# A change to a kernel

A Trainium2 kernel in raw Bass. Each change is traced through the code before it is run; then its result is given, and at the end why.

## The inputs

The reference program's inputs, by name, type and shape:

~~~text
x: float32 [1, 2048, 256]
ctx_1024: float32 [1, 1601, 256]
g_xattn: float32 [1]
g_ffn: float32 [1]
L0_xattn_Wq: float32 [256, 32]
L0_xattn_bq: float32 [32]
L0_xattn_Wk: float32 [256, 32]
L0_xattn_bk: float32 [32]
L0_xattn_Wv: float32 [256, 32]
L0_xattn_bv: float32 [32]
L0_xattn_Wo: float32 [32, 256]
L0_xattn_bo: float32 [256]
L0_ffn_router_w: float32 [256, 8]
L0_ffn_router_b: float32 [8]
L0_ffn_w1: float32 [8, 256, 1024]
L0_ffn_b1: float32 [8, 1024]
L0_ffn_w2: float32 [8, 1024, 256]
L0_ffn_b2: float32 [8, 256]
~~~

## The kernel

This version passes the check below. Parts that the changes do not touch are left out, as marked.

~~~python
from contextlib import ExitStack
import numpy as np
import concourse.bass as bass
from concourse import mybir
F32 = mybir.dt.float32
F32R = mybir.dt.float32r
BF16 = mybir.dt.bfloat16
F16 = mybir.dt.float16
I32 = mybir.dt.int32
U32 = mybir.dt.uint32
ALU = mybir.AluOpType
ACT = mybir.ActivationFunctionType
AX = mybir.AxisListType
P = 128
S = 2048
D = 256
KEYS = 1601
NH = 8
HD = 4
E = 8
TOPK = 512
FF = 1024
EPS = 1e-5
SCALE = 1.0 / np.sqrt(np.float32(D / NH))
QT = S // P
NC = 4
CT = QT // NC
CW = CT * P
NKT = -(-KEYS // P)
FULLKT = KEYS // P
KREST = KEYS - FULLKT * P
HG = 4
NG = NH // HG
KB = [(0, 512), (512, 512), (1024, 512), (1536, KREST)]
NKB = len(KB) * NG
MAXW = 401
MAXSTEP = 400
HALVES = CT * HG * 2
KROW_M = 24
BITS = 30
BIG = 4096.0
KD = D // P
NF = FF // P
NT = TOPK // P
C_ID, C_SEL, C_LOW, C_GRP = 0, 128, 256, 384
C_MASK = 512
C_HEAD = 517
C_PT = 521
C_ONE = C_PT + 2 * QT
C_ALL = C_ONE + 128
C_IOTA = C_ALL
C_END = C_IOTA + TOPK
def constants():
    c = np.zeros((P, C_END), np.float32)
    r = np.arange(P)
    c[:, C_ID:C_ID + P] = np.eye(P)
    c[:, C_SEL:C_SEL + P] = (r[:, None] == 32 * (r[None, :] // 32) + HD)
    c[:, C_LOW:C_LOW + P] = r[:, None] < r[None, :]
    c[:, C_GRP:C_GRP + P] = (r[:, None] // QT) == (r[None, :] // QT)
    part = (r % 32) // HD
    q_part = np.array([0, 0, 1, 1, 0, 2, 0, 0])[part]
    k_part = np.array([0, 1, 0, 1, 2, 0, 0, 0])[part]
    c[:, C_MASK + 0] = -1.0 * (q_part >= 1)
    c[:, C_MASK + 1] = -1.0 * (q_part >= 2)
    c[:, C_MASK + 2] = -1.0 * (k_part >= 1)
    c[:, C_MASK + 3] = -1.0 * (k_part >= 2)
    c[:, C_MASK + 4] = (r % 32 == KROW_M) | (r % 32 == KROW_M + 1)
    for hh in range(HG):
        c[:, C_HEAD + hh] = r // 32 == hh
    c[:, C_PT:C_PT + 2 * QT:2] = r[:, None]
    c[:, C_PT + 1:C_PT + 2 * QT:2] = np.arange(QT)[None, :]
    c[:, C_ONE:C_ONE + P] = 1.0
    c[:, C_IOTA:] = np.arange(TOPK)[None, :]
    bits = np.broadcast_to((1 << np.arange(BITS - 1, -1, -1)).astype(np.int32), (P, BITS))
    return c, np.ascontiguousarray(bits)
def build(nc, x, ctxt, g_x, g_f, Wq, bq, Wk, bk, Wv, bv, Wo, bo, rw, rb, w1, b1, w2, b2, cf, cbits, out, x2d):
    x_v = x.rearrange("o (p t) d -> (o p) t d", t=QT)
    out_v = out.rearrange("o (p t) d -> (o p) t d", t=QT)
    out_rows = out.rearrange("o s d -> (o s) d")
# ... lines 80 to 84 left out
    with es:
        def sb(name, shape, dt=F32):
            return es.enter_context(nc.sbuf_tensor(name, shape, dt))
        def sem(name):
            return es.enter_context(nc.semaphore(name))
        cst = sb("cst", [P, C_END])
        bits = sb("bits", [P, BITS], I32)
        ident = cst[:, C_ID:C_ID + P]
        ident_bf = sb("ident_bf", [P, P], BF16)
        low_bf = sb("low_bf", [P, P], BF16)
        grp_bf = sb("grp_bf", [P, P], BF16)
# ... lines 96 to 103 left out
        w2raw = sb("w2raw", [P, NF, D])
        w1h = sb("w1h", [P, KD, FF], F32R)
        w1l = sb("w1l", [P, KD, FF], F32R)
        w2h = sb("w2h", [P, NF, D], F32R)
        w2l = sb("w2l", [P, NF, D], F32R)
        arena = ExitStack()
        def ar(name, shape, dt=F32):
            return arena.enter_context(nc.sbuf_tensor(name, shape, dt))
# ... lines 112 to 149 left out
        with nc.sbuf_tensor("ctx_sb", [P, NKT, D], F32) as ctx_sb, nc.sbuf_tensor("ctxT", [P, KD, KEYS], F32) as ctxT:
# ... lines 151 to 156 left out
        toks = sb("toks", [P, NT, D])
# ... lines 158 to 160 left out
        h1h = sb("h1h", [P, NF, TOPK], F32R)
# ... lines 162 to 167 left out
        rsum = sb("rsum", [P, QT])
        score = sb("score", [P, E, QT])
        scoreT = sb("scoreT", [P, P])
        ge = sb("ge", [P, P])
        cand = sb("cand", [P, 1], I32)
        thr = sb("thr", [P, 1], I32)
        met = sb("met", [P, 1])
        cnt = sb("cnt", [P, 1], BF16)
        dthr = sb("dthr", [P, P])
        gteq = sb("gteq", [P, 2, E * QT], BF16)
        onesw = sb("onesw", [P, 2 * E * QT])
# ... lines 179 to 188 left out
        gall = sb("gall", [P, E, NT])
        idx_new = sb("idx_new", [P, NT], U32)
        idx_get = sb("idx_get", [P, NT], U32)
        idx_put = sb("idx_put", [P, NT], U32)
        ps = es.enter_context(nc.psum_tensor("ps", [P, 8, 512], F32))
        PV, JOB = 6, 7
        job = ps[:, JOB, :]
        s_cst, s_wts, s_gate, s_rwts, s_b1, s_b2 = [sem(n) for n in ("consts_in", "weights_in", "gates_in", "router_in", "b1_in", "b2_in")]
# ... lines 197 to 214 left out
        s_dve = sem("vector_chain")
        s_rd, s_re, s_sct, s_cnt, s_tot, s_dthr, s_thrb, s_gteq, s_rank, s_pos = [sem(n) for n in (
            "router_shifted", "router_exp", "score_transposed", "tile_counts", "expert_counts", "threshold_diag",
            "threshold_spread", "above_and_equal", "ranks", "positions")]
        s_score = sem("router_scores")
        s_oh, s_sl, s_slt, s_idx, s_idxt = [sem(n) for n in ("onehots", "slots", "slots_taken", "indices", "indices_taken")]
        s_ip, s_ig = sem("put_indices"), sem("get_indices")
        s_gat, s_tr, s_th, s_tl = sem("rows_gathered"), sem("rows_transposed"), sem("rows_high"), sem("rows_low")
        s_w1in, s_w2in, s_w1h, s_w1l, s_w2h, s_w2l = [sem(n) for n in ("w1_in", "w2_in", "w1_high", "w1_low", "w2_high", "w2_low")]
        s_W1, s_hf, s_hh, s_hl = sem("up_done"), sem("h_ready"), sem("h_high"), sem("h_low")
        s_W2, s_bi, s_eo, s_put = sem("down_done"), sem("b2_added"), sem("expert_out"), sem("rows_added")
        block = es.enter_context(nc.Block())
        def kt_rows(kt):
            return P if kt < FULLKT else KREST
        def at_least(eng, s, n):
            if isinstance(n, int) and n <= 0:
                return
            eng.wait_ge(s, n)
        def apart(eng, s, n):
            at_least(eng, s, n)
            if not isinstance(n, int):
                eng.nop(nofuse=True)
        MS = NKT - 2
        def halves_of(kt):
            return range(HALVES * min(kt, MS) // MS, HALVES * min(kt + 1, MS) // MS)
        @block.sync
        def _(sp):
            sp.sem_inc(s_x2st, 16)
            sp.dma_start(cst[:, :], cf).then_inc(s_cst, 16)
            for j in range(3):
                sp.dma_start(ctx_sb[:, 4 * j:4 * j + 4, :], ctx_v[:, 4 * j:4 * j + 4, :]).then_inc(s_ctx[j], 16)
            sp.dma_start(ctx_sb[0:KREST, FULLKT, :], ctxt[0, FULLKT * P:KEYS, :]).then_inc(s_ctx[3], 16)
            for t, w in ((wk_sb, Wk), (wq_sb, Wq), (wv_sb, Wv)):
                sp.dma_start(t[:, :, :], w.rearrange("(k p) n -> p k n", p=P)).then_inc(s_wts, 16)
            for j, b in enumerate((bq, bk, bv)):
                sp.dma_start(bias_sb[0:1, 32 * j:32 * j + 32], b.rearrange("(o n) -> o n", o=1)).then_inc(s_wts, 16)
            for c in range(NC):
                sp.dma_start(xs[:, CT * c:CT * c + CT, :], x_v[:, CT * c:CT * c + CT, :]).then_inc(s_x[c], 16)
            for j, g in enumerate((g_x, g_f)):
                sp.dma_start(gates[:, j:j + 1], g.partition_broadcast(P)).then_inc(s_gate, 16)
            sp.dma_start(bob[:, :], bo.partition_broadcast(P)).then_inc(s_gate, 16)
            sp.wait_ge(s_zero, 1)
            for h in range(NH):
                hh = h % HG
                sp.dma_start(wo_r[32 * hh:32 * hh + HD, h // HG, :], Wo[HD * h:HD * h + HD, :]).then_inc(s_rwts, 16)
            sp.dma_start(rw_sb[:, :, :], rw.rearrange("(k p) e -> p k e", p=P)).then_inc(s_rwts, 16)
            sp.dma_start(rb_sb[:, :], rb.rearrange("(e o) -> e o", o=1)).then_inc(s_rwts, 16)
            sp.dma_start(bits[:, :], cbits).then_inc(s_rwts, 16)
            sp.dma_start(b1_sb[:, :], b1.rearrange("e (f p) -> (e f) p", p=P)).then_inc(s_b1, 16)
            sp.dma_start(b2b[:, :, :], b2.rearrange("e h -> (e h)").partition_broadcast(P)).then_inc(s_b2, 16)
            sp.dma_start(w1raw[:, :, :], w1_v[:, 0, :, :]).then_inc(s_w1in, 16)
            sp.dma_start(w2raw[:, :, :], w2_v[:, 0, :, :]).then_inc(s_w2in, 16)
            with sp.Fori(0, NC) as c:
                sp.wait_ge(s_x1, 2 * c + 2)
                sp.dma_start(out_v[:, bass.ts(c, CT), :], xs[:, bass.ts(c, CT), :]).then_inc(s_out1, 16)
                sp.wait_ge(s_x2, c + 1)
                sp.dma_start(x2_v[:, bass.ts(c, CT), :], x2[:, :, :]).then_inc(s_x2st, 16)
            with sp.Fori(1, E) as e:
                sp.wait_ge(s_w1h, e)
                sp.wait_ge(s_w1l, e)
                sp.dma_start(w1raw[:, :, :], w1_v[:, bass.ds(e, 1), :, :]).then_inc(s_w1in, 16)
                sp.wait_ge(s_w2h, e)
                sp.wait_ge(s_w2l, e)
                sp.dma_start(w2raw[:, :, :], w2_v[:, bass.ds(e, 1), :, :]).then_inc(s_w2in, 16)
            sp.wait_ge(s_out1, 16 * NC)
            sp.wait_ge(s_x2st, 16 * (NC + 1))
            sp.wait_ge(s_put, 16 * NT * E)
        @block.gpsimd
        def _(pool):
# ... lines 284 to 286 left out
            nc.gpsimd.memset(wkr[:, :, :, :], 0.0)
            nc.gpsimd.memset(bqkr[:, :, :], 0.0).then_inc(s_zero, 1)
            nc.gpsimd.memset(mparts[:, :, :, :], 0.0).then_inc(s_zero, 1)
            nc.gpsimd.memset(vp[:, :, :, :, :], 0.0).then_inc(s_zero, 1)
            def rstd(c, mv, rs, s_mv, s_ve, s_rs):
                apart(pool, s_mv, c + 1)
                nc.gpsimd.tensor_scalar(rs[:, :], mv[:, :, 1], EPS, None, ALU.add).then_inc(s_ve, 1)
                apart(pool, s_ve, c + 1)
                nc.gpsimd.tensor_tensor(rs[:, :], rs[:, :], mhalfp[:, :], ALU.pow).then_inc(s_rs, 1)
            def add_bo(c):
                apart(pool, s_xn, c + 1)
                nc.gpsimd.tensor_tensor(xs[:, bass.ts(c, CT), :], xs[:, bass.ts(c, CT), :],
                                        bob[:, :].unsqueeze(1).to_broadcast([P, CT, D]), ALU.add).then_inc(s_xb, 1)
            rstd(0, mv1, rstd1, s_mv1, s_ve1, s_rs1)
            pool.wait_ge(s_bob, 1)
            add_bo(0)
            def chunk(i, last, first):
                if not last:
                    rstd(i + 1, mv1, rstd1, s_mv1, s_ve1, s_rs1)
                    add_bo(i + 1)
                if not first:
                    rstd(i - 1, mv2, rstd2, s_mv2, s_ve2, s_rs2)
# ... lines 309 to 312 left out
            rstd(NC - 1, mv2, rstd2, s_mv2, s_ve2, s_rs2)
            def w1_low(e):
                pool.wait_ge(s_w1h, e + 1)
                nc.gpsimd.tensor_tensor(w1l[:, :, :], w1raw[:, :, :], w1h[:, :, :].bitcast(F32), ALU.subtract).then_inc(s_w1l, 1)
            def w2_low(e):
                pool.wait_ge(s_w2h, e + 1)
                nc.gpsimd.tensor_tensor(w2l[:, :, :], w2raw[:, :, :], w2h[:, :, :].bitcast(F32), ALU.subtract).then_inc(s_w2l, 1)
            def gather(e):
                pool.wait_ge(s_idx, e + 1)
                nc.gpsimd.tensor_copy(idx_get[:, :], idx_new[:, :]).then_inc(s_ig, 1)
                pool.wait_ge(s_ig, e + 1)
                for t in range(NT):
                    nc.gpsimd.indirect_dma_start(
                        out=toks[:, t, :], out_offset=None, in_=x2d,
                        in_offset=bass.IndirectOffsetOnAxis(ap=idx_get[:, t:t + 1], axis=0)).then_inc(s_gat, 16)
            def scatter(e):
                for t in range(NT):
                    apart(pool, s_eo, NT * e + t + 1)
                    nc.gpsimd.indirect_dma_start(
                        out=out_rows, out_offset=bass.IndirectOffsetOnAxis(ap=idx_put[:, t:t + 1], axis=0),
                        in_=eo[:, t, :], in_offset=None, compute_op=ALU.add).then_inc(s_put, 16)
            w1_low(0)
            pool.wait_ge(s_x2st, 16 * (NC + 1))
            gather(0)
            w2_low(0)
            pool.wait_ge(s_out1, 16 * NC)
            def expert(e):
                pool.wait_ge(s_idx, e + 2)
                at_least(pool, s_put, 16 * NT * e)
                apart(pool, s_gat, 16 * NT * (e + 1))
                nc.gpsimd.tensor_copy(idx_put[:, :], idx_get[:, :]).then_inc(s_ip, 1)
                apart(pool, s_ip, e + 1)
                nc.gpsimd.tensor_copy(idx_get[:, :], idx_new[:, :]).then_inc(s_ig, 1)
                pool.wait_ge(s_ig, e + 2)
                apart(pool, s_tr, KD * (e + 1))
                for t in range(NT):
                    nc.gpsimd.indirect_dma_start(
                        out=toks[:, t, :], out_offset=None, in_=x2d,
                        in_offset=bass.IndirectOffsetOnAxis(ap=idx_get[:, t:t + 1], axis=0)).then_inc(s_gat, 16)
                w1_low(e + 1)
                scatter(e)
                w2_low(e + 1)
            expert(0)
            with pool.Fori(1, E - 1) as e:
                expert(e)
            pool.wait_ge(s_put, 16 * NT * (E - 1))
            nc.gpsimd.tensor_copy(idx_put[:, :], idx_get[:, :]).then_inc(s_ip, 1)
            pool.wait_ge(s_ip, E)
            scatter(E - 1)
        @block.scalar
        def _(act):
            act.wait_ge(s_gate, 48)
            nc.scalar.activation(tg[:, :], gates[:, :], ACT.Tanh).then_inc(s_tg, 1)
            def take(dst, src, s):
                return nc.scalar.activation(dst, src, ACT.Copy).then_inc(s, 1)
            def qk_bias(n, g, w, col, bank, s_ready, cnt_ready):
                act.wait_ge(s_ready, cnt_ready)
                at_least(act, s_rows, n - 1)
                nc.scalar.activation(xf[:, g, 0:w], ps[:, bank, 0:w], ACT.Identity,
                                     bias=biasqk[:, col:col + 1]).then_inc(s_xf, 1)
            for j in range(4):
                for k in range(KD):
# ... lines 375 to 383 left out
            def take_T(c):
                for k in range(KD):
                    act.wait_ge(s_T, KD * c + k + 1)
                    take(xnT[:, k, :], job, s_Tt)
# ... lines 388 to 390 left out
            def exps(c, g, kt, i0):
                w = kt_rows(kt)
                step = NKT * (2 * c + g) + kt
                par = (NKT * g + kt) % 2
                for hh in range(HG):
                    act.wait_ge(s_sc, HG * step + hh + 1)
                    if hh == 0:
                        at_least(act, s_pv, step - 1)
                    nc.scalar.activation(probs[0:w, par, hh, :], ps[0:w, hh % 2, :], ACT.Exp,
                                         scale=float(SCALE)).then_inc(s_ex, 1)
            def take_o(u, g):
                act.wait_ge(s_pv, NKT * (u + 1))
                take(osb[:, g, :], ps[:, PV, :], s_o)
            def take_X(c):
                for k in range(KD):
                    act.wait_ge(s_X, KD * c + k + 1)
                    take(x2T[:, k, :], job, s_Xt)
            def take_R(c):
                act.wait_ge(s_R, c + 1)
                nc.scalar.activation(lgT[:, :], ps[0:E, JOB, :], ACT.Identity, bias=rb_sb[:, :]).then_inc(s_lgT, 1)
# ... lines 411 to 436 left out
            take_o(2 * NC - 1, 1)
            def w1_high(e):
                act.wait_ge(s_w1in, 16 * (e + 1))
                take(w1h[:, :, :], w1raw[:, :, :], s_w1h)
            def w2_high(e):
                act.wait_ge(s_w2in, 16 * (e + 1))
                take(w2h[:, :, :], w2raw[:, :, :], s_w2h)
            take_X(NC - 1)
            take_R(NC - 1)
            act.wait_ge(s_rd, 1)
            nc.scalar.activation(rex[:, :, :], rex[:, :, :], ACT.Exp).then_inc(s_re, 1)
            w1_high(0)
            w2_high(0)
            def rows_high(e):
                for k in range(KD):
                    act.wait_ge(s_tr, KD * e + k + 1)
                    take(tokh[:, k, :], ps[:, 1 + k, :], s_th)
            rows_high(0)
            def expert(e, more):
                for f in range(NF):
                    n = NF * e + f
                    bank = 3 + f % 2
                    act.wait_ge(s_W1, n + 1)
                    at_least(act, s_hl, n - 1)
                    bias = b1T[:, bass.ds(n, 1)]
                    nc.scalar.activation(hf[:, f % 2, :], ps[:, bank, :], ACT.Relu, bias=bias).then_inc(s_hf, 1)
                    nc.scalar.activation(h1h[:, f, :], ps[:, bank, :], ACT.Relu, bias=bias).then_inc(s_hh, 1)
                    if f == 1:
                        if not (isinstance(e, int) and e == 0):
                            w2_high(e)
                if more:
                    rows_high(e + 1)
                    w1_high(e + 1)
                for t in range(NT):
                    n = NT * e + t
                    act.wait_ge(s_bi, n + 1)
                    if t == 0:
                        at_least(act, s_put, 16 * NT * e)
                    nc.scalar.activation(eo[:, t, :], biased[:, t % 2, :], ACT.Copy,
                                         scale=gall[:, bass.ds(e, 1), t]).then_inc(s_eo, 1)
            expert(0, True)
            with act.Fori(1, E - 1) as e:
# ... lines 479 to 481 left out
        def _(dve):
            chain = [0]
            def link(ins):
                chain[0] += 1
                ins.then_inc(s_dve, 1)
                dve.wait_ge(s_dve, chain[0])
            dve.wait_ge(s_cst, 16)
            nc.vector.tensor_copy(ident_bf[:, :], ident)
# ... lines 490 to 511 left out
            def ln_stats(c, src, st, mv, s_st, s_mv):
                for t in range(CT):
                    last = nc.vector.bn_stats(st[:, t, :], src(t))
                last.then_inc(s_st, 1)
                apart(dve, s_st, c + 1)
                for t in range(CT):
                    last = nc.vector.bn_aggr(mv[:, t, :], st[:, t, :])
                last.then_inc(s_mv, 1)
            def ln_apply(c, src, dst, mv, rs, s_rs, s_done):
                dve.wait_ge(s_rs, c + 1)
                for t in range(CT):
                    last = nc.vector.tensor_scalar(dst[:, t, :], src(t), mv[:, t, 0:1], rs[:, t:t + 1], ALU.subtract, ALU.mult)
                last.then_inc(s_done, 1)
            def xs_tile(c):
                return lambda t: xs[:, bass.ds(CT * c + t, 1), :]
            def ln1_stats(c):
                ln_stats(c, xs_tile(c), stats1, mv1, s_st1, s_mv1)
            def ln1_apply(c):
                at_least(dve, s_T, KD * c)
                ln_apply(c, xs_tile(c), xn, mv1, rstd1, s_rs1, s_xn)
            def ln2_stats(c):
                apart(dve, s_x1, 2 * c + 2)
                ln_stats(c, xs_tile(c), stats2, mv2, s_st2, s_mv2)
            def ln2_apply(c):
                dve.wait_ge(s_x2st, 16 * (c + 1))
                ln_apply(c, xs_tile(c), x2, mv2, rstd2, s_rs2, s_x2)
            def split(n, half, w, mask, dst):
                dve.wait_ge(s_xf, n + 1)
                src = xf[:, half, 0:w]
                nc.vector.tensor_copy(c1[:, 0:w], src).then_inc(s_c1, 1)
                dve.wait_ge(s_c1, n + 1)
                nc.vector.scalar_tensor_tensor(t1[:, 0:w], c1[:, 0:w], cst[:, C_MASK + mask:C_MASK + mask + 1], src,
                                               ALU.mult, ALU.add).then_inc(s_t1, 1)
                dve.wait_ge(s_t1, n + 1)
                nc.vector.tensor_copy(c2[:, 0:w], t1[:, 0:w]).then_inc(s_c2, 1)
                dve.wait_ge(s_c2, n + 1)
                nc.vector.scalar_tensor_tensor(dst, c2[:, 0:w], cst[:, C_MASK + mask + 1:C_MASK + mask + 2], t1[:, 0:w],
                                               ALU.mult, ALU.add).then_inc(s_rows, 1)
# ... lines 550 to 566 left out
            def max_half(u, j):
                dve.wait_ge(s_mm, HALVES * u + j + 1)
                b = 2 + 2 * (j % 2)
                nc.vector.tensor_reduce(mhalf[:, j:j + 1], ps[:, b:b + 2, 0:MAXW], AX.XY, ALU.max).then_inc(s_mr, 1)
            def max_parts(u):
                dve.wait_ge(s_mr, HALVES * (u + 1))
                nc.vector.tensor_reduce(nmax[:, :], mhalf[:, :].rearrange("p (n h) -> p n h", h=2), AX.X, ALU.max,
                                        negate=True).then_inc(s_nm, 1)
                dve.wait_ge(s_nm, u + 1)
                at_least(dve, s_mpl, u)
                nm = nmax[:, :].rearrange("p (t h) -> p t h", h=HG)
                nc.vector.tensor_copy(mparts[:, :, :, KROW_M], nm).then_inc(s_mhi, 1)
                dve.wait_ge(s_mhi, u + 1)
                nc.vector.tensor_tensor(mparts[:, :, :, KROW_M + 1], nm, mparts[:, :, :, KROW_M], ALU.subtract).then_inc(s_mp, 1)
            def q_full(u, c, g):
                dve.wait_ge(s_mpl, u + 1)
                at_least(dve, s_sc, HG * NKT * (u - 1))
                nc.vector.tensor_tensor(qfull[:, g, :], job, qrows[:, g, bass.ts(c, CW)], ALU.add).then_inc(s_qf, 1)
            def normalise(u, c, g):
                dve.wait_ge(s_S, u + 1)
                nc.vector.reciprocal(rec[:, :], job).then_inc(s_rec, 1)
                dve.wait_ge(s_rec, u + 1)
                nc.vector.tensor_tensor(onT[:, g, :], osb[:, g, :], rec[:, :], ALU.mult).then_inc(s_on, 1)
            def residual(c, j):
                dve.wait_ge(s_W, 2 * c + j + 1)
                dve.wait_ge(s_xb, c + 1)
                rows = xs[:, bass.ds(CT * c + 2 * j, 2), :]
                nc.vector.scalar_tensor_tensor(rows, job.rearrange("p (t d) -> p t d", t=2), tg[:, 0:1], rows,
                                               ALU.mult, ALU.add).then_inc(s_x1, 1)
            def take_L(c):
                dve.wait_ge(s_L, c + 1)
                nc.vector.tensor_copy(lg[:, bass.ts(c, CT), :], job[:, 0:CT * E].rearrange("p (t e) -> p t e", e=E)).then_inc(s_lg, 1)
# ... lines 599 to 653 left out
            dve.wait_ge(s_b1p, 1)
            nc.vector.tensor_copy(b1T[:, :], ps[:, 2, 0:E * NF]).then_inc(s_b1t, 1)
            take_L(c)
            dve.wait_ge(s_lg, NC)
# ... lines 658 to 660 left out
            nc.vector.tensor_tensor(rex[:, :, :], lg[:, :, :], rmax[:, :].unsqueeze(2).to_broadcast([P, QT, E]),
                                    ALU.subtract).then_inc(s_rd, 1)
            nc.vector.memset(thr[:, :], 0)
            nc.vector.memset(onesw[:, :], 1.0)
            nc.vector.tensor_copy(dat[:, :, :, 0:2], cst[:, C_PT:C_PT + 2 * QT].rearrange("p (t j) -> p t j", j=2)
                                  .unsqueeze(1).to_broadcast([P, E, QT, 2]))
            dve.wait_ge(s_re, 1)
            link(nc.vector.tensor_reduce(rsum[:, :], rex[:, :, :], AX.X, ALU.add))
            link(nc.vector.reciprocal(rsum[:, :], rsum[:, :]))
            nc.vector.tensor_tensor(score[:, :, :], rex[:, :, :].rearrange("p t e -> p e t"),
                                    rsum[:, :].unsqueeze(1).to_broadcast([P, E, QT]), ALU.mult).then_inc(s_score, 1)
            dve.wait_ge(s_sct, 1)
            link(nc.vector.tensor_copy(scoreT[:, :], ps[:, 0, 0:P]))
            base = chain[0]
            with dve.Fori(0, BITS) as b:
                nc.vector.tensor_tensor(cand[:, :], thr[:, :], bits[:, bass.ds(b, 1)], ALU.bitwise_or).then_inc(s_dve, 1)
                dve.wait_ge(s_dve, base + 3 * b + 1)
                nc.vector.tensor_scalar(ge[:, :], scoreT[:, :], cand[:, :].bitcast(F32), None, ALU.is_ge, ALU.add,
                                        accum_out=cnt[:, :]).then_inc(s_cnt, 1)
                dve.wait_ge(s_tot, b + 1)
                nc.vector.scalar_tensor_tensor(met[:, :], ps[:, 1, 0:1], float(TOPK), cand[:, :].bitcast(F32),
                                               ALU.is_ge, ALU.mult).then_inc(s_dve, 1)
                dve.wait_ge(s_dve, base + 3 * b + 2)
                nc.vector.tensor_tensor(thr[:, :].bitcast(F32), thr[:, :].bitcast(F32), met[:, :], ALU.max).then_inc(s_dve, 1)
                dve.wait_ge(s_dve, base + 3 * b + 3)
            chain[0] = base + 3 * BITS
            nc.vector.tensor_scalar(dthr[:, :], ident, thr[:, :].bitcast(F32), None, ALU.mult).then_inc(s_dthr, 1)
            dve.wait_ge(s_thrb, 1)
            sc_flat = score[:, :, :].rearrange("p e t -> p (e t)")
# ... lines 690 to 712 left out
            def onehots(e, ts):
                for t in ts:
                    if t == 0:
                        at_least(dve, s_sl, e)
                    ins = nc.vector.tensor_scalar(onehot[:, t, :], iota_h[:, :], pos[:, bass.ds(QT * e + t, 1)], None, ALU.is_equal)
                    if t == QT - 1:
                        ins.then_inc(s_oh, 1)
            s_slot = s_dve
            ch = chain[0]
            def slots(e):
                dve.wait_ge(s_sl, e + 1)
                nc.vector.tensor_copy(slot[:, :, :], ps[:, 0, 0:5 * NT].rearrange("p (t j) -> p t j", j=5)).then_inc(s_slt, 1)
                dve.wait_ge(s_slt, e + 1)
                at_least(dve, s_ig, e)
                nc.vector.scalar_tensor_tensor(idx_new[:, :], slot[:, :, 0], float(QT), slot[:, :, 1], ALU.mult, ALU.add).then_inc(s_idx, 1)
                nc.vector.tensor_tensor(gsum[:, :], slot[:, :, 2], slot[:, :, 3], ALU.add).then_inc(s_dve, 1)
                dve.wait_ge(s_dve, ch + 2 * e + 1)
                nc.vector.tensor_tensor(gsum[:, :], gsum[:, :], slot[:, :, 4], ALU.add).then_inc(s_dve, 1)
                dve.wait_ge(s_dve, ch + 2 * e + 2)
                nc.vector.tensor_scalar(gall[:, bass.ds(e, 1), :], gsum[:, :].unsqueeze(1), tg[:, 1:2], None, ALU.mult)
            def rows_low(e):
                for k in range(KD):
                    dve.wait_ge(s_th, KD * e + k + 1)
                    nc.vector.tensor_tensor(tokl[:, k, :], ps[:, 1 + k, :], tokh[:, k, :].bitcast(F32), ALU.subtract).then_inc(s_tl, 1)
# ... lines 737 to 742 left out
            def expert(e, more, more2):
                for f in range(NF):
                    n = NF * e + f
                    dve.wait_ge(s_hh, n + 1)
                    nc.vector.tensor_tensor(h1l[:, f, :], hf[:, f % 2, :], h1h[:, f, :].bitcast(F32), ALU.subtract).then_inc(s_hl, 1)
                    if more2:
                        onehots(e + 2, (2 * f, 2 * f + 1))
                if more:
                    rows_low(e + 1)
                if more2:
                    slots(e + 2)
                for t in range(NT):
                    n = NT * e + t
                    dve.wait_ge(s_W2, n + 1)
                    at_least(dve, s_eo, n - 1)
                    nc.vector.tensor_tensor(biased[:, t % 2, :].unsqueeze(1), ps[:, 5 + t % 2, 0:D].unsqueeze(1),
                                            b2b[:, bass.ds(e, 1), :], ALU.add).then_inc(s_bi, 1)
            expert(0, True, True)
            with dve.Fori(1, E - 2) as e:
# ... lines 762 to 765 left out
        def _(pe):
# ... lines 767 to 771 left out
            def k_project(j, g):
                lo, w = KB[j]
                n = NG * j + g
                pe.wait_ge(s_ctt, KD * (j + 1))
                at_least(pe, s_xf, n - 1)
                for k in range(KD):
                    last = mm(ps[:, 4 + g, 0:w], wkr[:, k, g, :], ctxT[:, k, lo:lo + w], start=(k == 0), stop=(k == KD - 1))
                last.then_inc(s_kp, 1)
            def transpose_xn(c, k):
                pe.wait_ge(s_xn, c + 1)
                for t in range(CT):
                    last = nc.tensor.transpose(job[:, P * t:P * t + P], xn[:, t, P * k:P * k + P], ident)
                last.then_inc(s_T, 1)
            def q_project(c, g):
                pe.wait_ge(s_Tt, KD * (c + 1))
                for k in range(KD):
                    last = mm(job, wqr[:, k, g, :], xnT[:, k, :], start=(k == 0), stop=(k == KD - 1))
                last.then_inc(s_Q, 1)
# ... lines 790 to 818 left out
            def max_scores(u, c, g, j):
                t, hh, half = j // (2 * HG), (j // 2) % HG, j % 2
                if j == 0:
                    pe.wait_ge(s_rows, NKB + u + 1)
                at_least(pe, s_mr, HALVES * u + j - 1)
                q = qrows[:, g, bass.ds(CW * c + P * t, P)]
                for b in range(2):
                    lo = MAXSTEP * (2 * half + b)
                    last = mm(ps[:, 2 + 2 * (j % 2) + b, 0:MAXW], q, kpad[:, HG * g + hh, lo:lo + MAXW], start=True, stop=True)
                last.then_inc(s_mm, 1)
            def place_max(u):
                pe.wait_ge(s_mp, u + 1)
                for t in range(CT):
                    last = mm(job[:, P * t:P * t + P], mparts[:, t, :, :].rearrange("p h r -> p (h r)"), ident_bf[:, :], start=True, stop=True)
                last.then_inc(s_mpl, 1)
            def pv(step, c, g, kt):
                w = kt_rows(kt)
                par = (NKT * g + kt) % 2
                pe.wait_ge(s_ex, HG * (step + 1))
                if kt == 0:
                    at_least(pe, s_o, 2 * c + g)
                for hh in range(HG):
                    last = mm(ps[32 * hh:32 * hh + 32, PV, :], vp[0:w, kt, g, hh, :], probs[0:w, par, hh, :],
                              start=(kt == 0), stop=(kt == NKT - 1))
                last.then_inc(s_pv, 1)
            def spread_sums(u, g):
                pe.wait_ge(s_o, u + 1)
                mm(job, cst[:, C_SEL:C_SEL + P], osb[:, g, :], start=True, stop=True).then_inc(s_S, 1)
            def wo(c, j):
                if j == 0:
                    pe.wait_ge(s_on, 2 * c + 2)
                for t in range(2):
                    for g in range(NG):
                        a = P * (2 * j + t)
                        last = mm(job[:, D * t:D * t + D], onT[:, g, a:a + P], wo_r[:, g, :], start=(g == 0), stop=(g == NG - 1))
                last.then_inc(s_W, 1)
            def transpose_x2(c, k):
                pe.wait_ge(s_x2, c + 1)
                for t in range(CT):
                    last = nc.tensor.transpose(job[:, P * t:P * t + P], x2[:, t, P * k:P * k + P], ident)
                last.then_inc(s_X, 1)
            def router(c):
                pe.wait_ge(s_Xt, KD * (c + 1))
                for k in range(KD):
                    last = mm(job[0:E, :], rw_sb[:, k, :], x2T[:, k, :], start=(k == 0), stop=(k == KD - 1))
                last.then_inc(s_R, 1)
            def transpose_logits(c):
                apart(pe, s_lgT, c + 1)
                for t in range(CT):
                    last = nc.tensor.transpose(job[:, E * t:E * t + E], lgT[:, P * t:P * t + P], cst[0:E, C_ID:C_ID + E])
                last.then_inc(s_L, 1)
# ... lines 870 to 879 left out
                def short(fn, reader, *a):
                    at_least(pe, *owner[0])
                    fn(*a)
                    owner[0] = reader
# ... lines 884 to 935 left out
            pe.wait_ge(s_b1, 16)
            nc.tensor.transpose(ps[:, 2, 0:E * NF], b1_sb[:, :], cst[0:E * NF, C_ID:C_ID + E * NF]).then_inc(s_b1p, 1)
            pe.wait_ge(s_x1, 2 * c + 2)
            transpose_x2(c, 0)
# ... lines 940 to 942 left out
            transpose_logits(c)
            pe.wait_ge(s_score, 1)
            nc.tensor.transpose(ps[:, 0, 0:P], score[:, :, :].rearrange("p e t -> p (e t)"), ident).then_inc(s_sct, 1)
            with pe.Fori(0, BITS) as b:
                pe.wait_ge(s_cnt, b + 1)
                mm(ps[:, 1, 0:1], grp_bf[:, :], cnt[:, :], start=True, stop=True).then_inc(s_tot, 1)
            pe.wait_ge(s_dthr, 1)
            mm(ps[:, 2, 0:P], cst[:, C_ONE:C_ONE + P], dthr[:, :], start=True, stop=True).then_inc(s_thrb, 1)
            pe.wait_ge(s_gteq, 1)
            mm(ps[:, 3, 0:256], low_bf[:, :], gteq[:, :, :].rearrange("p j n -> p (j n)"), start=True, stop=True)
            mm(ps[:, 4, 0:P], ones_bf[:, :], gteq[:, 0, :], start=True, stop=True).then_inc(s_rank, 1)
            pe.wait_ge(s_pos, 1)
            def fill_slots(e):
                pe.wait_ge(s_oh, e + 1)
                at_least(pe, s_slt, e)
                for s in range(NT):
                    for t in range(QT):
                        last = mm(ps[:, 0, 5 * s:5 * s + 5], onehot[:, t, P * s:P * s + P],
                                  dat[:, bass.ds(e, 1), t, :], start=(t == 0), stop=(t == QT - 1))
                last.then_inc(s_sl, 1)
            def transpose_rows(e):
                pe.wait_ge(s_gat, 16 * NT * (e + 1))
                at_least(pe, s_tl, KD * e)
                for k in range(KD):
                    for t in range(NT):
                        last = nc.tensor.transpose(ps[:, 1 + k, P * t:P * t + P], toks[:, t, P * k:P * k + P], ident)
                    last.then_inc(s_tr, 1)
            fill_slots(0)
            fill_slots(1)
            transpose_rows(0)
            def expert(e, more, more2):
                pe.wait_ge(s_w1h, e + 1)
                pe.wait_ge(s_w1l, e + 1)
                pe.wait_ge(s_th, KD * (e + 1))
                pe.wait_ge(s_tl, KD * (e + 1))
                for f in range(NF):
                    at_least(pe, s_hh, NF * e + f - 1)
                    terms = [(w, r, k) for k in range(KD) for w, r in ((w1h, tokh), (w1h, tokl), (w1l, tokh))]
                    for n, (w, r, k) in enumerate(terms):
                        last = mm(ps[:, 3 + f % 2, :], w[:, k, P * f:P * f + P], r[:, k, :], start=(n == 0), stop=(n == len(terms) - 1))
                    last.then_inc(s_W1, 1)
                if more:
                    transpose_rows(e + 1)
                if more2:
                    fill_slots(e + 2)
                pe.wait_ge(s_w2h, e + 1)
                pe.wait_ge(s_w2l, e + 1)
                for t in range(NT):
                    at_least(pe, s_bi, NT * e + t - 1)
                    for f in range(NF):
                        if t == 0:
                            pe.wait_ge(s_hl, NF * e + f + 1)
                        for n, (h, w) in enumerate(((h1h, w2h), (h1h, w2l), (h1l, w2h))):
                            last = mm(ps[:, 5 + t % 2, 0:D], h[:, f, P * t:P * t + P], w[:, f, :],
                                      start=(f == 0 and n == 0), stop=(f == NF - 1 and n == 2))
                    last.then_inc(s_W2, 1)
# ... lines 999 to 1003 left out
INS = ["x", "ctx_1024", "g_xattn", "g_ffn", "L0_xattn_Wq", "L0_xattn_bq", "L0_xattn_Wk", "L0_xattn_bk", "L0_xattn_Wv",
       "L0_xattn_bv", "L0_xattn_Wo", "L0_xattn_bo", "L0_ffn_router_w", "L0_ffn_router_b", "L0_ffn_w1", "L0_ffn_b1",
       "L0_ffn_w2", "L0_ffn_b2"]
def kernel(**inputs):
    import concourse.bacc as bacc
    from concourse.bass_utils import run_bass_kernel_spmd
    nc = bacc.Bacc("TRN2", target_bir_lowering=False, num_devices=1)
    arrays = {f"in_{n}": np.ascontiguousarray(inputs[n]) for n in INS}
    arrays["in_consts"], arrays["in_bits"] = constants()
    args = [nc.dram_tensor(n, a.shape, mybir.dt.from_np(a.dtype), kind="ExternalInput").ap() for n, a in arrays.items()]
    out = nc.dram_tensor("out", (1, S, D), F32, kind="ExternalOutput").ap()
    x2d = nc.dram_tensor("x2_rows", (S, D), F32, kind="Internal").ap()
    build(nc, *args, out, x2d)
    r = run_bass_kernel_spmd(nc, [arrays], core_ids=[0])
    return r.results[0]["out"]
~~~

## The check

Each version is built for the chip and then run in the instruction-level simulator with its race detector on. The run must end, and the outputs must be finite and agree with the reference within bounds. A version can fail by a data race, a semaphore race, a deadlock, NaN or inf, wrong values, a read of memory that it has not written, or a refusal by the build. The simulator fills memory that was never written with NaN and refuses most reads of bytes that still belong to an earlier tile.

## Change 1, to the kernel above

~~~diff
--- before.py
+++ after.py
@@ -38,9 +38,14 @@
 HALVES = CT * HG * 2
 KROW_M = 24
 BITS = 30
+DIGIT = 3
+WAYS = 1 << DIGIT
+STEPS = BITS // DIGIT
+TURNS = 2
 BIG = 4096.0
 KD = D // P
 NF = FF // P
+UP_BANKS = (3, 4)
 NT = TOPK // P
 C_ID, C_SEL, C_LOW, C_GRP = 0, 128, 256, 384
 C_MASK = 512
@@ -71,9 +76,9 @@
     c[:, C_PT + 1:C_PT + 2 * QT:2] = np.arange(QT)[None, :]
     c[:, C_ONE:C_ONE + P] = 1.0
     c[:, C_IOTA:] = np.arange(TOPK)[None, :]
-    bits = np.broadcast_to((1 << np.arange(BITS - 1, -1, -1)).astype(np.int32), (P, BITS))
-    return c, np.ascontiguousarray(bits)
-def build(nc, x, ctxt, g_x, g_f, Wq, bq, Wk, bk, Wv, bv, Wo, bo, rw, rb, w1, b1, w2, b2, cf, cbits, out, x2d):
+    digits = np.arange(WAYS)[None, :] << (DIGIT * np.arange(STEPS - 1, -1, -1))[:, None]
+    return c, np.ascontiguousarray(np.broadcast_to(digits.astype(np.int32), (P, STEPS, WAYS)))
+def build(nc, x, ctxt, g_x, g_f, Wq, bq, Wk, bk, Wv, bv, Wo, bo, rw, rb, w1, b1, w2, b2, cf, cdigits, out, x2d):
     x_v = x.rearrange("o (p t) d -> (o p) t d", t=QT)
     out_v = out.rearrange("o (p t) d -> (o p) t d", t=QT)
     out_rows = out.rearrange("o s d -> (o s) d")
@@ -88,7 +93,7 @@
         def sem(name):
             return es.enter_context(nc.semaphore(name))
         cst = sb("cst", [P, C_END])
-        bits = sb("bits", [P, BITS], I32)
+        digits = sb("digits", [P, STEPS, WAYS], I32)
         ident = cst[:, C_ID:C_ID + P]
         ident_bf = sb("ident_bf", [P, P], BF16)
         low_bf = sb("low_bf", [P, P], BF16)
@@ -169,10 +174,10 @@
         score = sb("score", [P, E, QT])
         scoreT = sb("scoreT", [P, P])
         ge = sb("ge", [P, P])
-        cand = sb("cand", [P, 1], I32)
+        cand = sb("cand", [P, WAYS], I32)
         thr = sb("thr", [P, 1], I32)
-        met = sb("met", [P, 1])
-        cnt = sb("cnt", [P, 1], BF16)
+        met = sb("met", [P, WAYS])
+        cnt = sb("cnt", [P, WAYS], BF16)
         dthr = sb("dthr", [P, P])
         gteq = sb("gteq", [P, 2, E * QT], BF16)
         onesw = sb("onesw", [P, 2 * E * QT])
@@ -189,6 +194,7 @@
         gall = sb("gall", [P, E, NT])
         idx_new = sb("idx_new", [P, NT], U32)
         idx_get = sb("idx_get", [P, NT], U32)
+        idx_mid = sb("idx_mid", [P, NT], U32)
         idx_put = sb("idx_put", [P, NT], U32)
         ps = es.enter_context(nc.psum_tensor("ps", [P, 8, 512], F32))
         PV, JOB = 6, 7
@@ -218,7 +224,7 @@
             "threshold_spread", "above_and_equal", "ranks", "positions")]
         s_score = sem("router_scores")
         s_oh, s_sl, s_slt, s_idx, s_idxt = [sem(n) for n in ("onehots", "slots", "slots_taken", "indices", "indices_taken")]
-        s_ip, s_ig = sem("put_indices"), sem("get_indices")
+        s_ip, s_im, s_ig = sem("put_indices"), sem("middle_indices"), sem("get_indices")
         s_gat, s_tr, s_th, s_tl = sem("rows_gathered"), sem("rows_transposed"), sem("rows_high"), sem("rows_low")
         s_w1in, s_w2in, s_w1h, s_w1l, s_w2h, s_w2l = [sem(n) for n in ("w1_in", "w2_in", "w1_high", "w1_low", "w2_high", "w2_low")]
         s_W1, s_hf, s_hh, s_hl = sem("up_done"), sem("h_ready"), sem("h_high"), sem("h_low")
@@ -259,7 +265,7 @@
                 sp.dma_start(wo_r[32 * hh:32 * hh + HD, h // HG, :], Wo[HD * h:HD * h + HD, :]).then_inc(s_rwts, 16)
             sp.dma_start(rw_sb[:, :, :], rw.rearrange("(k p) e -> p k e", p=P)).then_inc(s_rwts, 16)
             sp.dma_start(rb_sb[:, :], rb.rearrange("(e o) -> e o", o=1)).then_inc(s_rwts, 16)
-            sp.dma_start(bits[:, :], cbits).then_inc(s_rwts, 16)
+            sp.dma_start(digits[:, :, :], cdigits).then_inc(s_rwts, 16)
             sp.dma_start(b1_sb[:, :], b1.rearrange("e (f p) -> (e f) p", p=P)).then_inc(s_b1, 16)
             sp.dma_start(b2b[:, :, :], b2.rearrange("e h -> (e h)").partition_broadcast(P)).then_inc(s_b2, 16)
             sp.dma_start(w1raw[:, :, :], w1_v[:, 0, :, :]).then_inc(s_w1in, 16)
@@ -273,7 +279,7 @@
                 sp.wait_ge(s_w1h, e)
                 sp.wait_ge(s_w1l, e)
                 sp.dma_start(w1raw[:, :, :], w1_v[:, bass.ds(e, 1), :, :]).then_inc(s_w1in, 16)
-                sp.wait_ge(s_w2h, e)
+                sp.wait_ge(s_w2h, 4 * e)
                 sp.wait_ge(s_w2l, e)
                 sp.dma_start(w2raw[:, :, :], w2_v[:, bass.ds(e, 1), :, :]).then_inc(s_w2in, 16)
             sp.wait_ge(s_out1, 16 * NC)
@@ -315,16 +321,26 @@
                 pool.wait_ge(s_w1h, e + 1)
                 nc.gpsimd.tensor_tensor(w1l[:, :, :], w1raw[:, :, :], w1h[:, :, :].bitcast(F32), ALU.subtract).then_inc(s_w1l, 1)
             def w2_low(e):
-                pool.wait_ge(s_w2h, e + 1)
+                apart(pool, s_w2h, 4 * (e + 1))
                 nc.gpsimd.tensor_tensor(w2l[:, :, :], w2raw[:, :, :], w2h[:, :, :].bitcast(F32), ALU.subtract).then_inc(s_w2l, 1)
             def gather(e):
                 pool.wait_ge(s_idx, e + 1)
                 nc.gpsimd.tensor_copy(idx_get[:, :], idx_new[:, :]).then_inc(s_ig, 1)
+                apart(pool, s_tr, KD * e)
                 pool.wait_ge(s_ig, e + 1)
                 for t in range(NT):
                     nc.gpsimd.indirect_dma_start(
                         out=toks[:, t, :], out_offset=None, in_=x2d,
                         in_offset=bass.IndirectOffsetOnAxis(ap=idx_get[:, t:t + 1], axis=0)).then_inc(s_gat, 16)
+            def keep_put(e):
+                at_least(pool, s_put, 16 * NT * e)
+                apart(pool, s_im, e + 1)
+                nc.gpsimd.tensor_copy(idx_put[:, :], idx_mid[:, :]).then_inc(s_ip, 1)
+                apart(pool, s_ip, e + 1)
+            def keep_mid(e):
+                apart(pool, s_gat, 16 * NT * (e + 1))
+                nc.gpsimd.tensor_copy(idx_mid[:, :], idx_get[:, :]).then_inc(s_im, 1)
+                apart(pool, s_im, e + 1)
             def scatter(e):
                 for t in range(NT):
                     apart(pool, s_eo, NT * e + t + 1)
@@ -332,33 +348,28 @@
                         out=out_rows, out_offset=bass.IndirectOffsetOnAxis(ap=idx_put[:, t:t + 1], axis=0),
                         in_=eo[:, t, :], in_offset=None, compute_op=ALU.add).then_inc(s_put, 16)
             w1_low(0)
+            w2_low(0)
             pool.wait_ge(s_x2st, 16 * (NC + 1))
             gather(0)
-            w2_low(0)
+            keep_mid(0)
+            gather(1)
             pool.wait_ge(s_out1, 16 * NC)
-            def expert(e):
-                pool.wait_ge(s_idx, e + 2)
-                at_least(pool, s_put, 16 * NT * e)
-                apart(pool, s_gat, 16 * NT * (e + 1))
-                nc.gpsimd.tensor_copy(idx_put[:, :], idx_get[:, :]).then_inc(s_ip, 1)
-                apart(pool, s_ip, e + 1)
-                nc.gpsimd.tensor_copy(idx_get[:, :], idx_new[:, :]).then_inc(s_ig, 1)
-                pool.wait_ge(s_ig, e + 2)
-                apart(pool, s_tr, KD * (e + 1))
-                for t in range(NT):
-                    nc.gpsimd.indirect_dma_start(
-                        out=toks[:, t, :], out_offset=None, in_=x2d,
-                        in_offset=bass.IndirectOffsetOnAxis(ap=idx_get[:, t:t + 1], axis=0)).then_inc(s_gat, 16)
-                w1_low(e + 1)
+            def expert(e, more, more2):
+                if more:
+                    w1_low(e + 1)
+                keep_put(e)
+                if more:
+                    keep_mid(e + 1)
+                if more2:
+                    gather(e + 2)
                 scatter(e)
-                w2_low(e + 1)
-            expert(0)
-            with pool.Fori(1, E - 1) as e:
-                expert(e)
-            pool.wait_ge(s_put, 16 * NT * (E - 1))
-            nc.gpsimd.tensor_copy(idx_put[:, :], idx_get[:, :]).then_inc(s_ip, 1)
-            pool.wait_ge(s_ip, E)
-            scatter(E - 1)
+                if more:
+                    w2_low(e + 1)
+            expert(0, True, True)
+            with pool.Fori(1, E - 2) as e:
+                expert(e, True, True)
+            expert(E - 2, True, False)
+            expert(E - 1, False, False)
         @block.scalar
         def _(act):
             act.wait_ge(s_gate, 48)
@@ -438,15 +449,17 @@
             def w1_high(e):
                 act.wait_ge(s_w1in, 16 * (e + 1))
                 take(w1h[:, :, :], w1raw[:, :, :], s_w1h)
-            def w2_high(e):
+            def w2_high(e, piece):
                 act.wait_ge(s_w2in, 16 * (e + 1))
-                take(w2h[:, :, :], w2raw[:, :, :], s_w2h)
+                a = 2 * piece
+                take(w2h[:, a:a + 2, :], w2raw[:, a:a + 2, :], s_w2h)
             take_X(NC - 1)
             take_R(NC - 1)
             act.wait_ge(s_rd, 1)
             nc.scalar.activation(rex[:, :, :], rex[:, :, :], ACT.Exp).then_inc(s_re, 1)
             w1_high(0)
-            w2_high(0)
+            for piece in range(4):
+                w2_high(0, piece)
             def rows_high(e):
                 for k in range(KD):
                     act.wait_ge(s_tr, KD * e + k + 1)
@@ -455,18 +468,17 @@
             def expert(e, more):
                 for f in range(NF):
                     n = NF * e + f
-                    bank = 3 + f % 2
+                    bank = UP_BANKS[f % 2]
                     act.wait_ge(s_W1, n + 1)
                     at_least(act, s_hl, n - 1)
                     bias = b1T[:, bass.ds(n, 1)]
+                    nc.scalar.activation(h1h[:, f, :], ps[:, bank, :], ACT.Relu, bias=bias).then_inc(s_hh, 1)
                     nc.scalar.activation(hf[:, f % 2, :], ps[:, bank, :], ACT.Relu, bias=bias).then_inc(s_hf, 1)
-                    nc.scalar.activation(h1h[:, f, :], ps[:, bank, :], ACT.Relu, bias=bias).then_inc(s_hh, 1)
-                    if f == 1:
-                        if not (isinstance(e, int) and e == 0):
-                            w2_high(e)
+                    if 1 <= f <= 4 and not (isinstance(e, int) and e == 0):
+                        w2_high(e, f - 1)
                 if more:
+                    w1_high(e + 1)
                     rows_high(e + 1)
-                    w1_high(e + 1)
                 for t in range(NT):
                     n = NT * e + t
                     act.wait_ge(s_bi, n + 1)
@@ -661,6 +673,7 @@
             nc.vector.tensor_tensor(rex[:, :, :], lg[:, :, :], rmax[:, :].unsqueeze(2).to_broadcast([P, QT, E]),
                                     ALU.subtract).then_inc(s_rd, 1)
             nc.vector.memset(thr[:, :], 0)
+            nc.vector.memset(cnt[:, 0:1], float(P))
             nc.vector.memset(onesw[:, :], 1.0)
             nc.vector.tensor_copy(dat[:, :, :, 0:2], cst[:, C_PT:C_PT + 2 * QT].rearrange("p (t j) -> p t j", j=2)
                                   .unsqueeze(1).to_broadcast([P, E, QT, 2]))
@@ -672,18 +685,24 @@
             dve.wait_ge(s_sct, 1)
             link(nc.vector.tensor_copy(scoreT[:, :], ps[:, 0, 0:P]))
             base = chain[0]
-            with dve.Fori(0, BITS) as b:
-                nc.vector.tensor_tensor(cand[:, :], thr[:, :], bits[:, bass.ds(b, 1)], ALU.bitwise_or).then_inc(s_dve, 1)
+            def search_step(b):
+                nc.vector.tensor_tensor(cand[:, :].unsqueeze(1), thr[:, :].unsqueeze(1).to_broadcast([P, 1, WAYS]),
+                                        digits[:, bass.ds(b, 1), :], ALU.bitwise_or).then_inc(s_dve, 1)
                 dve.wait_ge(s_dve, base + 3 * b + 1)
-                nc.vector.tensor_scalar(ge[:, :], scoreT[:, :], cand[:, :].bitcast(F32), None, ALU.is_ge, ALU.add,
-                                        accum_out=cnt[:, :]).then_inc(s_cnt, 1)
+                for v in range(1, WAYS):
+                    last = nc.vector.tensor_scalar(ge[:, :], scoreT[:, :], cand[:, v:v + 1].bitcast(F32), None, ALU.is_ge, ALU.add,
+                                                   accum_out=cnt[:, v:v + 1])
+                last.then_inc(s_cnt, 1)
                 dve.wait_ge(s_tot, b + 1)
-                nc.vector.scalar_tensor_tensor(met[:, :], ps[:, 1, 0:1], float(TOPK), cand[:, :].bitcast(F32),
+                nc.vector.scalar_tensor_tensor(met[:, :], ps[:, 1, 0:WAYS], float(TOPK), cand[:, :].bitcast(F32),
                                                ALU.is_ge, ALU.mult).then_inc(s_dve, 1)
                 dve.wait_ge(s_dve, base + 3 * b + 2)
-                nc.vector.tensor_tensor(thr[:, :].bitcast(F32), thr[:, :].bitcast(F32), met[:, :], ALU.max).then_inc(s_dve, 1)
+                nc.vector.tensor_reduce(thr[:, :].bitcast(F32), met[:, :], AX.X, ALU.max).then_inc(s_dve, 1)
                 dve.wait_ge(s_dve, base + 3 * b + 3)
-            chain[0] = base + 3 * BITS
+            with dve.Fori(0, TURNS) as turn:
+                for j in range(STEPS // TURNS):
+                    search_step(STEPS // TURNS * turn + j)
+            chain[0] = base + 3 * STEPS
             nc.vector.tensor_scalar(dthr[:, :], ident, thr[:, :].bitcast(F32), None, ALU.mult).then_inc(s_dthr, 1)
             dve.wait_ge(s_thrb, 1)
             sc_flat = score[:, :, :].rearrange("p e t -> p (e t)")
@@ -743,14 +762,14 @@
             def expert(e, more, more2):
                 for f in range(NF):
                     n = NF * e + f
-                    dve.wait_ge(s_hh, n + 1)
+                    dve.wait_ge(s_hf, n + 1)
                     nc.vector.tensor_tensor(h1l[:, f, :], hf[:, f % 2, :], h1h[:, f, :].bitcast(F32), ALU.subtract).then_inc(s_hl, 1)
                     if more2:
-                        onehots(e + 2, (2 * f, 2 * f + 1))
+                        onehots(e + 2, range(3 * f, min(3 * f + 3, QT)))
+                if more2:
+                    slots(e + 2)
                 if more:
                     rows_low(e + 1)
-                if more2:
-                    slots(e + 2)
                 for t in range(NT):
                     n = NT * e + t
                     dve.wait_ge(s_W2, n + 1)
@@ -943,9 +962,10 @@
             transpose_logits(c)
             pe.wait_ge(s_score, 1)
             nc.tensor.transpose(ps[:, 0, 0:P], score[:, :, :].rearrange("p e t -> p (e t)"), ident).then_inc(s_sct, 1)
-            with pe.Fori(0, BITS) as b:
-                pe.wait_ge(s_cnt, b + 1)
-                mm(ps[:, 1, 0:1], grp_bf[:, :], cnt[:, :], start=True, stop=True).then_inc(s_tot, 1)
+            with pe.Fori(0, TURNS) as turn:
+                for j in range(STEPS // TURNS):
+                    pe.wait_ge(s_cnt, STEPS // TURNS * turn + j + 1)
+                    mm(ps[:, 1, 0:WAYS], grp_bf[:, :], cnt[:, :], start=True, stop=True).then_inc(s_tot, 1)
             pe.wait_ge(s_dthr, 1)
             mm(ps[:, 2, 0:P], cst[:, C_ONE:C_ONE + P], dthr[:, :], start=True, stop=True).then_inc(s_thrb, 1)
             pe.wait_ge(s_gteq, 1)
@@ -976,16 +996,16 @@
                 pe.wait_ge(s_th, KD * (e + 1))
                 pe.wait_ge(s_tl, KD * (e + 1))
                 for f in range(NF):
-                    at_least(pe, s_hh, NF * e + f - 1)
+                    at_least(pe, s_hf, NF * e + f - 1)
                     terms = [(w, r, k) for k in range(KD) for w, r in ((w1h, tokh), (w1h, tokl), (w1l, tokh))]
                     for n, (w, r, k) in enumerate(terms):
-                        last = mm(ps[:, 3 + f % 2, :], w[:, k, P * f:P * f + P], r[:, k, :], start=(n == 0), stop=(n == len(terms) - 1))
+                        last = mm(ps[:, UP_BANKS[f % 2], :], w[:, k, P * f:P * f + P], r[:, k, :], start=(n == 0), stop=(n == len(terms) - 1))
                     last.then_inc(s_W1, 1)
                 if more:
                     transpose_rows(e + 1)
                 if more2:
                     fill_slots(e + 2)
-                pe.wait_ge(s_w2h, e + 1)
+                pe.wait_ge(s_w2h, 4 * (e + 1))
                 pe.wait_ge(s_w2l, e + 1)
                 for t in range(NT):
                     at_least(pe, s_bi, NT * e + t - 1)
@@ -1009,7 +1029,7 @@
     from concourse.bass_utils import run_bass_kernel_spmd
     nc = bacc.Bacc("TRN2", target_bir_lowering=False, num_devices=1)
     arrays = {f"in_{n}": np.ascontiguousarray(inputs[n]) for n in INS}
-    arrays["in_consts"], arrays["in_bits"] = constants()
+    arrays["in_consts"], arrays["in_digits"] = constants()
     args = [nc.dram_tensor(n, a.shape, mybir.dt.from_np(a.dtype), kind="ExternalInput").ap() for n, a in arrays.items()]
     out = nc.dram_tensor("out", (1, S, D), F32, kind="ExternalOutput").ap()
     x2d = nc.dram_tensor("x2_rows", (S, D), F32, kind="Internal").ap()
~~~

### Trace

1. Hunks in order.
- Constants: `DIGIT`=3, `WAYS`=8, `STEPS`=10, `TURNS`=2, `UP_BANKS`=(3,4), the same banks as `3 + f % 2`.
- `bits` becomes `digits` [128,10,8] int32. `cand`, `met` and `cnt` widen to 8 columns. `idx_mid` and `s_im` are new.
- Sync: loads `digits`; waits for `s_w2h` at `4 * e`.
- Pool: `w2_low` waits 4(e+1); `gather` gains an `s_tr` wait; new `keep_put` and `keep_mid`; the gather runs two experts ahead.
- Scalar: `w2_high` in four pieces; `h1h` written before `hf`; `w1_high` before `rows_high`.
- Vector: `memset` of `cnt[:, 0:1]`; radix-8 search; waits `s_hf`; three onehots per f; `slots` before `rows_low`.
- Tensor: the count matmul writes `ps[:, 1, 0:8]`; waits `s_hf` and `s_w2h` at 4(e+1).

2. Search values. Column 0 of `digits` is 0, so `cand[:, 0]` equals `thr`. `cnt[:, 0]`=128 is summed over 16 partitions to 2048 ≥ 512, so `met[:, 0]`=`thr` and the max never falls. Counts up to 128 are exact in bf16. The first step's largest candidate is 7<<27 = 0x38000000, a finite positive float. Ten digits cover bits 29..0, as before. Counts fall as the candidate rises, so the max picks the largest digit that still reaches 512.

3. Search ordering. Each step adds 3 to `s_dve`; b runs 0..4, then 5..9; `chain[0] = base + 30` matches. `s_cnt` and `s_tot` each reach 10.
- The `memset` of `cnt[:, 0:1]` precedes `link` waits and the `s_cnt` increment that the matmul waits for.
- `cnt` of step b+1 is rewritten after `dve.wait_ge(s_tot, b + 1)`.
- The matmul of step b+1 overwrites bank 1 after `s_cnt`≥b+2, which follows the read into `met`.
- The seven `tensor_scalar` ops overwrite `ge` back to back on one engine. The Trainium skill (PSUM page) states that the Vector queue is strict FIFO, and the search reads only `cnt`, so values are unaffected. How the detector treats this write-after-write, the Trainium skill does not say. It stays a minor risk.

4. `w2h` pieces. Expert 0's four pieces give `s_w2h`=4, and expert e's pieces at f=1..4 give 4(e+1); sync, pool and tensor use these counts. Can a piece overwrite `w2h` during the down matmuls of e−1? At f=1 the scalar engine has waited `s_W1`≥8e+2, and the up matmuls of e follow the down matmuls of e−1 in program order, in which matmuls complete. That closes it. `w2_low(e)` follows `s_w2h`≥4(e+1) and inherits this order.

5. `hf` and `h1h` swap. The vector subtract and the reuse of banks 3 and 4 now wait on `s_hf`, the later of the two activations, so both are covered. `w1_high(e+1)` follows the `s_W1` wait at f=7, so all up matmuls of e are finished before `w1h` changes.

6. Pool index chain. `keep_mid(e)` waits `s_gat`≥64(e+1), so the gather's reads of `idx_get` are complete before `gather(e+1)` overwrites it. `keep_put(e)` waits `s_put`≥64e and `s_im`≥e+1, copies, then waits `s_ip` before `keep_mid(e+1)` overwrites `idx_mid`. Trip e=0: put=idx0, mid=idx1, get=idx2. Trip e=6: put=idx6, mid=idx7, no gather. Trip e=7: put=idx7. `toks` is overwritten after `s_tr`≥2e. `transpose_rows(e)` waits 64(e+1), and `gather(e+1)` cannot issue before that count is reached, so later increments cannot fill it.

7. `idx_new`: who writes, who reads. The writer in `slots(e)` is guarded by `at_least(dve, s_ig, e)`. The reader in `gather(e)` is `tensor_copy(idx_get, idx_new).then_inc(s_ig, 1)` after `s_idx`≥e+1. `slots(2)` needs `s_ig`≥2, which `gather(1)` gives in the prologue. `slots(7)` needs 7, from `gather(6)` in the pool's expert 4. The guard holds on every trip.

8. Does the earlier `slots(e+2)` close a cycle? It waits `s_sl`≥e+3 from `fill_slots(e+2)`, which the tensor engine issues after `transpose_rows(e+1)`. That function waits `s_gat`≥64(e+2) and `s_tl`≥2(e+1).
- The `s_tl` count comes from `rows_low(e)`, in the vector engine's expert e−1, which is already done.
- The `s_gat` count comes from `gather(e+1)` in the pool's expert e−1. It sits behind `w1_low(e)`, `keep_put(e-1)` and `s_idx`≥e+2 from `slots(e+1)`, all of which belong to earlier trips.
- `fill_slots(e+2)` waits `s_oh`≥e+3. f=5 gives `range(15, 16)`, which holds t=15 and the increment; f=6 and f=7 give empty ranges.
No cycle arises in the steady state.

9. Prologue. `gather(1)` needs `s_idx`≥2 and `s_tr`≥2. `transpose_rows(0)` follows `fill_slots(1)`, which needs `s_slt`≥1 and `s_oh`≥2. The vector prologue, lines 737 to 742, is left out. The printed loop starts at `slots(2)`, so `slots(0)` and `slots(1)` precede it, and `slots(1)` needs only `s_ig`≥1 from `gather(0)`. `w2_low(0)` now precedes the `s_x2st` wait. It needs `s_w2h`≥4, which follows `s_re`, and the router path to `s_re` has no printed wait on pool work after the last `rstd`. `w1_low(0)` already stood at the same point.

10. Scalar order. `w1_high(e+1)` waits `s_w1in`≥16(e+2). Sync trip e+1 needs `s_w1h` and `s_w1l`≥e+1, after trip e has waited `s_w2h`≥4e and `s_w2l`≥e. `w2_low(e-1)` ends the pool's expert e−2, after `scatter(e-2)`, which is earlier work. The pool's `w1_low(e+1)` opens its expert e and follows `w2_low(e)`, which needs the pieces from the scalar engine's expert e at f≤4. Those need `s_W1`, hence `s_w1l`≥e+1 from the pool's expert e−1 opening, and `s_w2in`≥16(e+1) from sync trip e. All are reachable. `w1l` is overwritten after `s_w1h`≥e+2, which follows the up matmuls of e.

11. PSUM banks with the new vector order. `slots` reads bank 0 while the scalar engine reads banks 1 and 2, which are different banks. `rows_low` reads bank 1+k after `s_th`, and the next transposes wait `s_tl`. `fill_slots(e+3)` waits `s_slt`≥e+3. The up matmuls wait `s_th` and `s_tl` at 2(e+1).

12. Removed waits. The old `pool.wait_ge(s_idx, e + 2)` also ordered nothing else that is now exposed. `tokh` is rewritten after `s_tr`, which follows the up matmuls. `gall[e+2]` is now written before `rows_low` and the `s_bi` increments, so its readers remain ordered. `onehot` rewrites keep `at_least(dve, s_sl, e)` at t=0, while t=1,2 follow it on the queue. `scatter(e)` issues after `s_put`≥64e, so accumulating DMAs of different experts never overlap.

13. Legality and space. Growth is about 350 bytes per partition plus one semaphore. The pointer scalar `cand[:, v:v + 1]` is fp32 by bitcast. The `met` op takes one PSUM input. The pool's register-valued waits are separated by `apart` or by an instruction, except in `keep_put`, where `at_least` precedes `apart`, the same pairing as the removed `at_least(s_put)`/`apart(s_gat)`. `apart(pool, s_tr, …)` precedes the `s_ig` wait and supplies its nop.

14. Weighing. No printed line gives a race, a cycle or a wrong value. The riskiest new access is the overwrite of `idx_mid` in `keep_mid(e + 1)`, closed by `apart(pool, s_ip, e + 1)` in `keep_put`. Next is the `toks` overwrite, closed by `apart(pool, s_tr, KD * e)`. The remaining risks are the repeated writes to `ge` and register use in the unrolled search loop. The version is forecast to pass.

Verdict before the run: it passes the check (chance of passing: 66 in 100).

### Result

The version failed with a data race.

~~~text
RaceCondition: Single-core race (core 0)
WRITE(ge) without proper synchronization with prior op WRITE(ge) which is DVE instruction #544, but this WRITE is only synchronized with DVE instructions through #543.
Prior Instruction I-2902 : DVE TensorScalarPtr wait:S[vector_chain]>=R[DVE_tmp_2899] out=[dt.float32@ge_set:[[128, 128], [1, 128]], dt.bfloat16@cnt_set+1:[[8, 128], [1, 1]]] in=[dt.float32@scoreT_set:[[128, 128], [1, 128]], dt.float32@cand_set+1:[[8, 128], [1, 1]]] op0=AluOpType.is_ge reverse0=False op1=AluOpType.add reverse1=False apply_transpose=False is_tensor_scalar_addr=False is_scalar_tensor_tensor=False is_tensor_tensor_scan=False negate_second_output=False 
Current Instruction I-2903 : DVE TensorScalarPtr out=[dt.float32@ge_set:[[128, 128], [1, 128]], dt.bfloat16@cnt_set+2:[[8, 128], [1, 1]]] in=[dt.float32@scoreT_set:[[128, 128], [1, 128]], dt.float32@cand_set+2:[[8, 128], [1, 1]]] op0=AluOpType.is_ge reverse0=False op1=AluOpType.add reverse1=False apply_transpose=False is_tensor_scalar_addr=False is_scalar_tensor_tensor=False is_tensor_tensor_scan=False negate_second_output=False 
~~~

## Trying a fix

Step 3 found this write-after-write and called it a minor risk. I-2902, DVE #544, writes all of `ge` for `cnt` column 1; I-2903 writes it again for column 2, synchronised only through #543. A repair needs separate destinations; banks 2 and 3 are idle during the search.

~~~diff
--- before.py
+++ after.py
@@ -691,5 +691,6 @@
                 dve.wait_ge(s_dve, base + 3 * b + 1)
                 for v in range(1, WAYS):
-                    last = nc.vector.tensor_scalar(ge[:, :], scoreT[:, :], cand[:, v:v + 1].bitcast(F32), None, ALU.is_ge, ALU.add,
+                    a = P * (v % 4)
+                    last = nc.vector.tensor_scalar(ps[:, 2 + v // 4, a:a + P], scoreT[:, :], cand[:, v:v + 1].bitcast(F32), None, ALU.is_ge, ALU.add,
                                                    accum_out=cnt[:, v:v + 1])
                 last.then_inc(s_cnt, 1)
~~~

The seven outputs occupy disjoint 128-column pieces of banks 2 and 3. The next step rewrites them after `s_tot`, which follows the seventh operation's `s_cnt`; the tensor engine returns to bank 2 after `s_dthr` and bank 3 after `s_gteq`. No SBUF is added. The new risks are an fp32 PSUM output beside the bf16 `accum_out`, and an older user of those banks in left-out lines. A later fault could also have been hidden. Passing is likely. Chance of passing: 80 in 100.

The patched version passed the check.

The run confirms that separate destinations cure the fault: the overlap is gone, no order is added, and all of change 1 stays. It was not run on a chip. "A repair needs separate destinations" is too strong, since a semaphore wait between the operations would also order them. That banks 2 and 3 are idle rests partly on left-out lines. The patch gives up those banks during the search, and beyond its allocation no printed line uses `ge` any more.

## Why change 1 failed

The deciding rule comes from the message: the race detector wants a wait between two vector-engine instructions that write the same bytes, and queue order alone does not satisfy it. Before the change `ge` was written once per trip, and `s_cnt`, then `s_tot`, then the `s_dve` waits ordered one write before the next.

The VectorE page of the Trainium skill warns of a same-engine read-after-write. Here nothing printed reads `ge` and each `cnt` column has one writer, so likely only the checker objects.

The trace in hindsight. Step 3 found the exact lines and then dismissed them: "The seven `tensor_scalar` ops overwrite `ge` back to back on one engine … It stays a minor risk." It argued from FIFO order and an unread result that values are unaffected, and left the detector's answer open. The check fails a version on unordered accesses whatever the values.

The printed loop showed that only `last` increments a semaphore and that no wait lies between v=1 and v=2. The overlap therefore occurs on every schedule, already at b=0.

Step 14's "No printed line gives a race" is false, and it ranked `idx_mid` and `toks` above this pair. Step 13's growth of "about 350 bytes" recounts to 286: 200 + 28 + 28 + 14 + 16. The patched version passed with the rest of change 1 untouched, so no second fault was hidden behind this one in the check.

To carry over. When a change turns one instruction per trip into several on the same engine, check whether they write the same bytes, unread scratch outputs beside `accum_out` included. In this raw Bass kernel the race detector refused two Vector writes to one tile that had only queue order between them.
